# A change to a kernel

A Trainium2 kernel in raw Bass. Each change is traced through the code before it is run; then its result is given, and at the end why.

## The inputs

From the reference program:

~~~python
kernel_name = 'mk_dlrm_tower_d1_rec_r8_f29b60'
~~~

The reference program's inputs, by name, type and shape:

~~~text
r_dense_features: float32 [2048, 128]
ids: int32 [2048, 26]
tbl_0: float32 [1000, 128]
tbl_1: float32 [125000, 128]
tbl_2: float32 [12500, 128]
tbl_3: float32 [1250, 128]
tbl_4: float32 [12500, 128]
tbl_5: float32 [1000, 128]
tbl_6: float32 [1250, 128]
tbl_7: float32 [1000, 128]
tbl_8: float32 [1000, 128]
tbl_9: float32 [1000, 128]
tbl_10: float32 [12500, 128]
tbl_11: float32 [1000, 128]
tbl_12: float32 [1250, 128]
tbl_13: float32 [1250, 128]
tbl_14: float32 [1250, 128]
tbl_15: float32 [1000, 128]
tbl_16: float32 [1000, 128]
tbl_17: float32 [12500, 128]
tbl_18: float32 [1250, 128]
tbl_19: float32 [1250, 128]
tbl_20: float32 [1000, 128]
tbl_21: float32 [1000, 128]
tbl_22: float32 [1250, 128]
tbl_23: float32 [1000, 128]
tbl_24: float32 [1250, 128]
tbl_25: float32 [12500, 128]
W_top1: float32 [607, 512]
b_top1: float32 [512]
W_top2: float32 [512, 256]
b_top2: float32 [256]
W_top3: float32 [256, 1]
~~~

## The kernel

This version passes the check below. Lines that stand in the diff are not repeated here, as marked.

~~~python
from contextlib import ExitStack
import numpy as np
import concourse.bass as bass
from concourse import mybir
F32 = mybir.dt.float32
F32R = mybir.dt.float32r
F16 = mybir.dt.float16
I32 = mybir.dt.int32
ALU = mybir.AluOpType
ACT = mybir.ActivationFunctionType
P = 128
TABLES = 26
# ... lines 13 to 19 stand in the diff
GATHERED_TABLES = [f for f in range(TABLES) if f not in HOT_TABLES]
GATHERED = len(GATHERED_TABLES)
FEATURES = [0] + [1 + f for f in GATHERED_TABLES + HOT_TABLES]
# ... lines 23 to 28 stand in the diff
GROUP = 256
# ... lines 30 to 36 stand in the diff
UNIT_P = UNITS * N // CHUNKS
H1, H2 = 512, 256
H1_CHUNKS, H2_CHUNKS = H1 // P, H2 // P
BLOCK = 4
TILE_BLOCKS = P // BLOCK
# ... lines 42 to 61 stand in the diff
        def sb(name, shape, dtype):
            return ctx.enter_context(nc.sbuf_tensor(name, shape, dtype))
        def ps(name, shape):
            return ctx.enter_context(nc.psum_tensor(name, shape, F32))
        def sem(name):
            return ctx.enter_context(nc.semaphore(name))
        identity_sb = sb("identity_sb", [P, P], F32)
        late_sb = sb("late_sb", [P, HALF], I32)
        w1d_sb = sb("w1d_sb", [P, H1], F32)
        w1d_hi = sb("w1d_hi", [P, H1], F32R)
        w1d_lo = sb("w1d_lo", [P, H1], F32R)
        w1u_hi = sb("w1u_hi", [UNIT_P, CHUNKS, H1], F32R)
        w1u_lo = sb("w1u_lo", [UNIT_P, CHUNKS, H1], F32R)
        w2_hi = sb("w2_hi", [P, H1_CHUNKS, H2], F32R)
        w2_lo = sb("w2_lo", [P, H1_CHUNKS, H2], F32R)
        w3_sb = sb("w3_sb", [P, H2_CHUNKS], F32)
        b1_sb = sb("b1_sb", [P, H1_CHUNKS], F32)
# ... lines 79 to 91 stand in the diff
        dense_hi = sb("dense_hi", [P, BLOCK, GROUP_BLOCKS], F32R)
        dense_lo = sb("dense_lo", [P, BLOCK, GROUP_BLOCKS], F32R)
        hidden1_hi = sb("hidden1_hi", [P, H1_CHUNKS, GROUP], F32R)
        hidden1_lo = sb("hidden1_lo", [P, H1_CHUNKS, GROUP], F32R)
        scratch = sb("scratch", [P, 4, GROUP], F32)
        y_sb = sb("y_sb", [P, TILE_COUNT], F32)
        def by_chunk(at):
            return at.rearrange("p (s c q) -> p s c q", s=BLOCK, c=CHUNKS)
        packed_raw = by_chunk(scratch[0:UNIT_P, 0:CHUNKS, :].rearrange("p c b -> p (c b)"))
        hidden1_raw = scratch[:, 0:2, :]
# ... lines 102 to 112 stand in the diff
        transpose_ps = ps("transpose_ps", [P, 2, PER_BANK, P])
        gram_ps = ps("gram_ps", [P, 2, 512])
        hot_ids_ps = ps("hot_ids_ps", [P, 512])
        hot_ps = ps("hot_ps", [P, 512])
        mlp_ps = ps("mlp_ps", [P, 2, 512])
        weights_loaded = sem("weights_loaded")
        pieces_loaded = sem("pieces_loaded")
        const_loaded = sem("const_loaded")
        late_loaded = sem("late_loaded")
        ids_loaded = [sem(f"ids_loaded{i}") for i in range(SLOTS)]
        gathered = [[sem(f"gathered{i}_{u}") for u in range(TILE_BANKS)] for i in range(TILES)]
        dense_loaded = [sem(f"dense_loaded{i}") for i in range(TILES)]
# ... lines 125 to 131 stand in the diff
        one_hot_ready = sem("one_hot_ready")
        hot_ready = sem("hot_ready")
        hot_copied = sem("hot_copied")
        banks_zeroed = sem("banks_zeroed")
        weights_hi = sem("weights_hi")
        weights_lo = sem("weights_lo")
        w1_summed = sem("w1_summed")
        transposed = sem("transposed")
        embed_copied = sem("embed_copied")
        gram_ready = sem("gram_ready")
        late_copied = sem("late_copied")
        early_copied = sem("early_copied")
        units_stored = sem("units_stored")
        units_packed = sem("units_packed")
        dense_split_hi = sem("dense_split_hi")
        dense_split_lo = sem("dense_split_lo")
        units_hi = sem("units_hi")
        units_lo = sem("units_lo")
        hidden1_split = sem("hidden1_split")
        mlp_ready = sem("mlp_ready")
        mlp_copied = sem("mlp_copied")
        y_stored = sem("y_stored")
        pieces = [(landing[c][0:UNIT_P], w1u_hi[:, c, :], w1u_lo[:, c, :]) for c in range(CHUNKS)]
        pieces.append((scratch[:, :, :], w2_hi[:, :, :], w2_lo[:, :, :]))
        pieces.append((w1d_sb[:, :], w1d_hi[:, :], w1d_lo[:, :]))
        def features(u):
# ... lines 158 to 166 stand in the diff
            return gram_ps[:, i % 2, 0:ROUND_BLOCKS * N].rearrange("p (q m) -> p q m", m=N)[:, :, first:last]
        def unit_slot(buf, r, first, last):
            return units[:, buf, first:last, r * ROUND_BLOCKS:(r + 1) * ROUND_BLOCKS].rearrange("p k q -> p q k")
        block = ctx.enter_context(nc.Block())
        @block.sync
        def _(sp):
            def load_ids(t, slot):
                sp.dma_start(ids_sb[:, slot, :], ids[bass.ds(t * P, P), :]).then_inc(ids_loaded[slot], 16)
            def load_dense(t, t2):
                sp.dma_start(rows[:, t2, 0, :], dense[bass.ds(t * P, P), :]).then_inc(dense_loaded[t2], 16)
# ... lines 177 to 184 stand in the diff
                sp.wait_ge(units_stored, 16 * (g + 1))
                by_row = bounce.rearrange("(s n) x -> s (n x)", s=BLOCK)[:, 0:N * UNITS * GROUP_BLOCKS]
                sp.dma_start(landing.rearrange("p s c q -> p s (c q)"),
                             by_row.rearrange("s (p x) -> p s x", p=UNIT_P)).then_inc(units_packed, 16)
            def group(g, buf, loads=(True, True), last_weights=False, landing=packed_raw):
                for t2 in range(TILES):
                    if loads[0]:
                        sp.wait_ge(transposed, TRANSPOSE_USES * g + TILE_BANKS * (t2 + 1))
                        load_dense(TILES * (g + 1) + t2, t2)
                    if loads[1]:
                        load_ids(TILES * (g + 2) + t2, buf * TILES + t2)
                if last_weights:
                    sp.wait_ge(weights_lo, CHUNKS)
                    sp.dma_start(scratch[:, :, :], w2.rearrange("(c p) h -> p c h", p=P)).then_inc(weights_loaded, 16)
                    sp.dma_start(w1a_sb, w1_again).then_inc(weights_loaded, 16)
                    sp.wait_ge(weights_lo, CHUNKS + 1)
                    sp.wait_ge(w1_summed, 1)
                pack(g, buf, landing)
            load_ids(0, 0)
            sp.dma_start(identity_sb[:, :], identity).then_inc(const_loaded, 16)
            sp.dma_start(row_numbers_sb[:, :], row_numbers).then_inc(const_loaded, 16)
            load_hot_table(0)
            load_hot_table(1)
            for slot in range(1, SLOTS):
                load_ids(slot, slot)
            for t2 in range(TILES):
                load_dense(t2, t2)
# ... lines 212 to 225 stand in the diff
                group(2 * i, 0)
                group(2 * i + 1, 1)
            group(GROUPS - 2, 0, loads=(True, False))
            sp.wait_ge(units_packed, 16 * (GROUPS - 1))
            group(GROUPS - 1, 1, loads=(False, False), landing=last_packed_raw)
            sp.wait_ge(mlp_copied, MLP_USES * GROUPS + 2)
            sp.dma_start(y.rearrange("(t p) c -> t (p c)", p=P), y_rows).then_inc(y_stored, 16)
            sp.wait_ge(y_stored, 16)
        @block.gpsimd
        def _(pool):
            def gather(i, slot, first):
                t2 = slot % TILES
                pool.wait_ge(ids_loaded[slot], 16 * (i + 1))
                for u in range(TILE_BANKS):
                    if not first:
                        pool.wait_ge(transposed, TILE_BANKS * (SLOTS * i + slot - TILES) + u + 1)
                    for f in gathers(u):
                        table = GATHERED_TABLES[f - 1]
# ... lines 244 to 251 stand in the diff
                for slot in range(SLOTS):
                    gather(i, slot, False)
        def next_tile(g, buf, t2):
            return (g, buf, 1) if t2 == 0 else (g + 1, 1 - buf, 0)
        @block.scalar
# ... lines 257 to 265 stand in the diff
                src = mlp_ps[:, m % 2, 0:GROUP]
                if m < H1_CHUNKS:
                    if m >= 2:
                        act.wait_ge(hidden1_split, H1_CHUNKS * g + m - 1)
                    nc.scalar.activation(hidden1_raw[:, m % 2, :], src, ACT.Relu, bias=b1_sb[:, m:m + 1])
                    nc.scalar.activation(hidden1_hi[:, m, :], src, ACT.Relu, bias=b1_sb[:, m:m + 1]).then_inc(mlp_copied, 1)
                elif m < H1_CHUNKS + H2_CHUNKS:
                    c = m - H1_CHUNKS
                    nc.scalar.activation(hidden2[:, c, :].rearrange("p (q s) -> p s q", s=BLOCK),
                                         src.rearrange("p (s q) -> p s q", s=BLOCK),
# ... lines 276 to 286 stand in the diff
            def late_columns(g, buf, r):
                act.wait_ge(gram_ready, ROUNDS * g + r + 1)
# ... lines 289 to 307 stand in the diff
                            mlp_copy(g - 1, 1 - buf, n)
                        elif step == "W" and not mlp_before and n < len(pieces):
# ... lines 310 to 316 stand in the diff
                    act.wait_ge(pieces_loaded, 16 * CHUNKS)
                elif n == CHUNKS:
                    act.wait_ge(weights_loaded, 16 * 6)
                else:
                    act.wait_ge(w1_summed, 1)
                loaded, hi, _ = pieces[n]
                nc.scalar.copy(hi, loaded).then_inc(weights_hi, 1)
            split_hi(0)
            for step, n in [(x[0], int(x[1:])) for x in FIRST_STEPS]:
                if step == "H" and n % 2 == 0 and n // 2 + 1 < HOT:
                    split_hi(n // 2 + 1)
                elif step == "H" and n % 2 == 1:
                    hot_copy(0, n // 2, 0)
                elif step == "Q":
                    embed_copy(0, 0, 0, n)
            group(0, 0, STEPS, False)
            for i in range(GROUPS // 2 - 1):
# ... lines 334 to 340 stand in the diff
            act.wait_ge(mlp_ready, MLP_USES * GROUPS + 1)
            nc.scalar.copy(y_rows, mlp_ps[0:TILE_COUNT, 1, 0:P]).then_inc(mlp_copied, 1)
        @block.vector
        def _(dve):
            def early_columns(g, buf, r):
                dve.wait_ge(late_copied, ROUNDS * g + r + 1)
# ... lines 347 to 370 stand in the diff
                lower(landing, packed_hi[:, :, :, :], packed_lo[:, :, :, :]).then_inc(units_lo, 1)
            def hidden1_lower(g, m):
                dve.wait_ge(mlp_copied, MLP_USES * g + m + 2)
                lower(hidden1_raw[:, m % 2, :], hidden1_hi[:, m, :], hidden1_lo[:, m, :]).then_inc(hidden1_split, 1)
# ... lines 375 to 389 stand in the diff
                            hidden1_lower(g - 1, n)
                        elif step == "W" and not mlp_before and n <= CHUNKS:
                            dve.wait_ge(weights_hi, n + 1)
                            lower(*pieces[n]).then_inc(weights_lo, 1)
                        elif step == "W" and not mlp_before and n == len(pieces):
                            dve.wait_ge(weights_hi, n)
                            lower(*pieces[n - 1]).then_inc(weights_lo, 1)
# ... lines 397 to 421 stand in the diff
        @block.tensor
        def _(pe):
            def transposes(g, buf, t2, u, first=False):
                use = t2 * TILE_BANKS + u
                if u == 0:
                    pe.wait_ge(dense_loaded[t2], 16 * (g + 1))
                pe.wait_ge(gathered[t2][u], 16 * len(gathers(u)) * (g + 1))
                if not (first and use < 2):
                    pe.wait_ge(embed_copied, TRANSPOSE_USES * g + use - 1)
# ... lines 431 to 472 stand in the diff
                return nc.tensor.matmul(out, w[1], x[0], start=False, stop=stop)
            def mlp(g, buf, m):
                out = mlp_ps[:, m % 2, 0:GROUP]
                need = H1_CHUNKS + H2_CHUNKS if m == H1_CHUNKS + H2_CHUNKS else max(m - 1, 0)
                pe.wait_ge(mlp_copied, MLP_USES * g + need + 1)
                if m < H1_CHUNKS:
                    h = slice(m * P, (m + 1) * P)
                    if m == 0:
                        pe.wait_ge(dense_split_lo, g + 1)
                    three_products(out, (w1d_hi[:, h], w1d_lo[:, h]), (dense_hi[:, :, :], dense_lo[:, :, :]), True, False)
                    if m == 0:
                        pe.wait_ge(units_lo, g + 1)
                    for c in range(CHUNKS):
                        last = three_products(out, (w1u_hi[:, c, h], w1u_lo[:, c, h]),
                                              (packed_hi[:, :, c, :], packed_lo[:, :, c, :]), False, c == CHUNKS - 1)
                elif m < H1_CHUNKS + H2_CHUNKS:
                    h = slice((m - H1_CHUNKS) * P, (m - H1_CHUNKS + 1) * P)
                    for c in range(H1_CHUNKS):
                        if m == H1_CHUNKS:
                            pe.wait_ge(hidden1_split, H1_CHUNKS * g + c + 1)
                        last = three_products(out, (w2_hi[:, c, h], w2_lo[:, c, h]),
                                              (hidden1_hi[:, c, :], hidden1_lo[:, c, :]), c == 0, c == H1_CHUNKS - 1)
                else:
                    for t in range(TILES):
                        for c in range(H2_CHUNKS):
                            last = nc.tensor.matmul(out[:, t:t + 1], hidden2[:, c, t * P:(t + 1) * P], w3_sb[:, c:c + 1],
                                                    start=(c == 0), stop=(c == H2_CHUNKS - 1))
                last.then_inc(mlp_ready, 1)
            def group(g, buf, steps, first=False):
                for t2 in range(TILES):
                    for step, n in [(x[0], int(x[1:])) for x in steps[t2]]:
                        if step == "G":
# ... lines 505 to 512 stand in the diff
                            mlp(g - 1, 1 - buf, n)
# ... lines 514 to 523 stand in the diff
            group(0, 0, STEPS, first=True)
            pe.wait_ge(weights_loaded, 16 * 6)
            pe.wait_ge(weights_lo, len(pieces))
            for i in range(GROUPS // 2 - 1):
                group(2 * i + 1, 1, STEPS)
                group(2 * i + 2, 0, STEPS)
            group(GROUPS - 1, 1, LAST_STEPS)
            for m in range(MLP_USES):
                mlp(GROUPS - 1, 1, m)
            pe.wait_ge(mlp_copied, MLP_USES * GROUPS + 1)
            nc.tensor.transpose(mlp_ps[0:TILE_COUNT, 1, 0:P], y_sb[:, :], identity_sb[:, :]).then_inc(mlp_ready, 1)
def unit_rows():
    def pair(i, j):
        i, j = min(i, j), max(i, j)
        return P + i * N - i * (i + 1) // 2 + (j - i - 1)
    seen, rows = set(), -np.ones((N, UNITS), int)
    for k in range(UNITS):
        for n in range(N):
            m = k - 1 if k and k <= n < k + HALF else HALF + k
            row = pair(FEATURES[n], FEATURES[m]) if n != m else -1
            if row not in seen | {-1}:
                seen.add(row)
                rows[n, k] = row
    assert len(seen) == N * (N - 1) // 2
    return rows.reshape(-1)
def by_partition(x):
    return np.ascontiguousarray(x.reshape(-1, P).T)
def kernel(**inputs):
    import concourse.bacc as bacc
    from concourse.bass_utils import run_bass_kernel_spmd
    a = {name: np.asarray(x) for name, x in inputs.items()}
    pairs = P + N * (N - 1) // 2
    w1 = a["W_top1"]
    where = unit_rows()
    w1_units = np.zeros((UNITS * N, H1), w1.dtype)
    w1_units[where >= 0] = w1[where[where >= 0]]
    late = np.zeros((BLOCK, 32, HALF), np.int32)
# ... lines 561 to 567 stand in the diff
        "b1": by_partition(a["b_top1"]), "w2": a["W_top2"], "b2": by_partition(a["b_top2"]), "w3": by_partition(a["W_top3"]),
        "identity": np.eye(P, dtype=np.float32), "late_rows": late.reshape(P, HALF),
    }
    nc = bacc.Bacc("TRN2", target_bir_lowering=False, num_devices=1)
    aps = {n: nc.dram_tensor(n, x.shape, mybir.dt.from_np(x.dtype), kind="ExternalInput").ap() for n, x in given.items()}
    y = nc.dram_tensor("y", (B, 1), F32, kind="ExternalOutput").ap()
    bounce = nc.dram_tensor("bounce", (P, UNITS * GROUP_BLOCKS), F32, kind="Internal").ap()
    tables = [aps.pop(f"table{f}") for f in range(TABLES)]
    dlrm_tower(nc, tables=tables, bounce=bounce, y=y, **aps)
    result = run_bass_kernel_spmd(nc, [given], core_ids=[0])
    return result.results[0]["y"]
~~~

## The check

Each version is built for the chip and then run in the instruction-level simulator with its race detector on. The run must end, and the outputs must be finite and agree with the reference within bounds. A version can fail by a data race, a semaphore race, a deadlock, NaN or inf, wrong values, a read of memory that it has not written, or a refusal by the build. The simulator fills memory that was never written with NaN and refuses most reads of bytes that still belong to an earlier tile.

## Change 1, to the kernel above

~~~diff
--- before.py
+++ after.py
@@ -13,7 +13,7 @@
 N = TABLES + 1
 B = 2048
 HOT_ROWS = 1000
-HOT = 8
+HOT = 10
 ROWS = [1000, 125000, 12500, 1250, 12500, 1000, 1250, 1000, 1000, 1000, 12500, 1000, 1250, 1250, 1250, 1000, 1000,
         12500, 1250, 1250, 1000, 1000, 1250, 1000, 1250, 12500]
 HOT_TABLES = [f for f in range(TABLES) if ROWS[f] == HOT_ROWS][:HOT]
@@ -23,6 +23,7 @@
 HOT_FEATURE = 1 + GATHERED
 HOT_P = 125
 HOT_STEPS = HOT_ROWS // HOT_P
+HOT_CUT = 112
 HALF_STEPS = HOT_STEPS // 2
 LOOKUPS = 2 * HOT
 TILE_COUNT = B // P
@@ -30,7 +31,10 @@
 GROUPS = B // GROUP
 TILES = GROUP // P
 SLOTS = 2 * TILES
-RAW_PLACES = TILES * N // HOT_STEPS
+EMBED_SLOTS = TILES + 1
+SLOT_PLACES = N // HOT_STEPS
+RAW_PLACES = SLOT_PLACES + 1
+RING = 3
 HALF = N // 2
 UNITS = HALF + 1
 CHUNKS = 3
@@ -42,20 +46,22 @@
 GROUP_BLOCKS = GROUP // BLOCK
 ROUND_BLOCKS = 16
 TILE_ROUNDS = TILE_BLOCKS // ROUND_BLOCKS
+PARTS = 2
+PART_BLOCKS = ROUND_BLOCKS // PARTS
 ROUNDS = TILES * TILE_ROUNDS
 PER_BANK = 4
 TILE_BANKS = -(-HOT_FEATURE // PER_BANK)
 TRANSPOSE_USES = TILES * TILE_BANKS
 MLP_USES = H1_CHUNKS + H2_CHUNKS + 1
 STEPS = [
-    "B0 D0 G0 H0 H1 Q0 G1 H2 Q1 H3 S0 Q2 H4 Q3 H5 W0 M0 H6 W1 M1 Q4 M2 H7 W2 M3".split(),
-    "G0 H8 M4 H9 Q0 M5 H10 Q1 H11 M6 H12 Q2 H13 W3 Q3 H14 W4 Q4 H15 W5 G1".split(),
+    "D0 S0 M0 G0 Q0 G1 M1 G2 Q1 W0 M2 G3 H0 M3 H1 Q2 H2 W1 H3 Q3 H4 H5 W2 Q4 H6 H7".split(),
+    "G0 H8 G1 H9 Q0 H10 G2 H11 M4 G3 H12 Q1 H13 W3 M5 H14 Q2 H15 W4 M6 H16 Q3 H17 W5 Q4 H18 H19".split(),
 ]
 LAST_STEPS = [
-    "D0 G0 Q0 G1 Q1 S0 Q2 M0 Q3 M1 Q4".split(),
-    "G0 G1 M2 M3 M4 M5 M6".split(),
+    "D0 S0 M0 G0 Q0 G1 M1 G2 Q1 M2 G3 M3 Q2 M4 M5 Q3 M6 Q4".split(),
+    "G0 G1 G2 G3".split(),
 ]
-FIRST_STEPS = "H0 H1 H2 Q0 H3 H4 H5 Q1 H6 H7 H8 Q2 H9 H10 H11 Q3 H12 H13 Q4 H14 H15".split()
+FIRST_STEPS = "H0 H1 H2 Q0 H3 H4 H5 H6 Q1 H7 H8 H9 H10 Q2 H11 H12 H13 H14 Q3 H15 H16 H17 Q4 H18 H19".split()
 def dlrm_tower(nc, dense, ids, hot_ids, row_numbers, tables, w1_dense, w1_again, w1_units, b1, w2, b2, w3, identity, late_rows, bounce, y):
     ctx = ExitStack()
     with ctx:
@@ -79,13 +85,13 @@
         b2_sb = sb("b2_sb", [P, H2_CHUNKS], F32)
         ids_sb = sb("ids_sb", [P, SLOTS, TABLES], I32)
         rows = sb("rows", [P, TILES, HOT_FEATURE, P], F32)
-        hot_ids_sb = sb("hot_ids_sb", [P, B], F16)
-        selector = sb("selector", [P, HOT], F16)
+        hot_ids_sb = sb("hot_ids_sb", [HOT * GROUPS, GROUP], F16)
+        selector = sb("selector", [HOT * GROUPS, HOT * GROUPS], F16)
         row_numbers_sb = sb("row_numbers_sb", [HOT_P, HOT_STEPS], F32)
         table_hi = sb("table_hi", [HOT_P, HOT, HOT_STEPS, P], F32R)
         table_lo = sb("table_lo", [HOT_P, HOT, HOT_STEPS, P], F32R)
-        one_hot = sb("one_hot", [HOT_P, 2, HALF_STEPS, GROUP], F32R)
-        embed_t = sb("embed_t", [P, SLOTS, P, N], F32)
+        one_hot = sb("one_hot", [HOT_P, RING, HALF_STEPS, GROUP], F32R)
+        embed_t = sb("embed_t", [P, EMBED_SLOTS, P, N], F32)
         units = sb("units", [P, 2, UNITS, GROUP_BLOCKS], F32)
         packed_hi = sb("packed_hi", [UNIT_P, BLOCK, CHUNKS, GROUP_BLOCKS], F32R)
         packed_lo = sb("packed_lo", [UNIT_P, BLOCK, CHUNKS, GROUP_BLOCKS], F32R)
@@ -102,11 +108,10 @@
         last_packed_raw = by_chunk(rows[0:UNIT_P, 0, 0:2 * CHUNKS, :].rearrange("p c d -> p (c d)"))
         hidden2 = scratch[:, 2:4, :]
         y_rows = scratch[0:TILE_COUNT, 0, 0:P]
-        place = embed_t[0:HOT_P, TILES:SLOTS].rearrange("p t b f -> p (t b f)")
-        raw_tables = []
-        for k in range(HOT):
-            at = k % RAW_PLACES * HOT_STEPS * P
-            raw_tables.append(place[:, at:at + HOT_STEPS * P].rearrange("p (j d) -> p j d", d=P))
+        spare = embed_t[0:HOT_P, TILES].rearrange("p b f -> p (b f)")
+        places = [spare[:, at * HOT_STEPS * P:(at + 1) * HOT_STEPS * P] for at in range(SLOT_PLACES)]
+        places.append(scratch[0:HOT_P, :, :].rearrange("p c b -> p (c b)"))
+        raw_tables = [places[k % RAW_PLACES].rearrange("p (j d) -> p j d", d=P) for k in range(HOT)]
         landing = [scratch[:, 0:2, :].rearrange("p c b -> p (c b)"), scratch[:, 2:4, :].rearrange("p c b -> p (c b)"),
                    units[:, 1].rearrange("p k q -> p (k q)")[:, 0:H1]]
         w1a_sb = landing[2]
@@ -125,7 +130,6 @@
         raw_loaded = [sem(f"raw_loaded{k}") for k in range(HOT)]
         hi_split = sem("hi_split")
         lo_split = sem("lo_split")
-        hot_ids_zeroed = sem("hot_ids_zeroed")
         hot_ids_loaded = sem("hot_ids_loaded")
         selector_ready = sem("selector_ready")
         hot_ids_ready = sem("hot_ids_ready")
@@ -158,9 +162,14 @@
             return range(PER_BANK * u, min(HOT_FEATURE, PER_BANK * (u + 1)))
         def gathers(u):
             return [f for f in features(u) if f > 0]
-        def dense_columns(buf):
-            whole = embed_t[:, buf * TILES:(buf + 1) * TILES, :, 0]
-            return whole.rearrange("p t (q s) -> p s t q", s=BLOCK)
+        def embed_slot(g, t2):
+            return (TILES * g + t2) % EMBED_SLOTS
+        def over_group(g, f):
+            first, last = embed_slot(g, 0), embed_slot(g, 1)
+            tiles = slice(first, last + 1) if first < last else slice(first, None, last - first)
+            return embed_t[:, tiles, :, f]
+        def dense_columns(g):
+            return over_group(g, 0).rearrange("p t (q s) -> p s t q", s=BLOCK)
         def by_tile(columns):
             return columns[:, :, :].rearrange("p s (t q) -> p s t q", t=TILES)
         def gram_slot(i, first, last):
@@ -177,8 +186,9 @@
             def load_hot_table(k):
                 if k >= RAW_PLACES:
                     sp.wait_ge(lo_split, k - RAW_PLACES + 1)
-                sp.dma_start(raw_tables[k], tables[HOT_TABLES[k]].rearrange("(p j) d -> p j d", p=HOT_P)).then_inc(
-                    raw_loaded[k], 16)
+                for p in (slice(0, HOT_CUT), slice(HOT_CUT, HOT_P)):
+                    sp.dma_start(raw_tables[k][p],
+                                 tables[HOT_TABLES[k]].rearrange("(p j) d -> p j d", p=HOT_P)[p]).then_inc(raw_loaded[k], 16)
             def pack(g, buf, landing):
                 sp.wait_ge(early_copied, ROUNDS * (g + 1))
                 sp.dma_start(bounce, units[:, buf].rearrange("p k q -> p (k q)")).then_inc(units_stored, 16)
@@ -212,14 +222,15 @@
             sp.dma_start(late_sb[:, :], late_rows).then_inc(late_loaded, 16)
             for k in range(2, min(HOT, RAW_PLACES)):
                 load_hot_table(k)
-            for c in range(CHUNKS):
-                sp.dma_start(pieces[c][0], w1_units.rearrange("(p c) h -> c p h", c=CHUNKS)[c]).then_inc(pieces_loaded, 16)
             sp.dma_start(w1d_sb[:, :], w1_dense).then_inc(weights_loaded, 16)
             sp.dma_start(b1_sb[:, :], b1).then_inc(weights_loaded, 16)
             sp.dma_start(b2_sb[:, :], b2).then_inc(weights_loaded, 16)
             sp.dma_start(w3_sb[:, :], w3).then_inc(weights_loaded, 16)
             for k in range(RAW_PLACES, HOT):
                 load_hot_table(k)
+            sp.wait_ge(lo_split, HOT)
+            for c in range(CHUNKS):
+                sp.dma_start(pieces[c][0], w1_units.rearrange("(p c) h -> c p h", c=CHUNKS)[c]).then_inc(pieces_loaded, 16)
             group(0, 0, last_weights=True)
             group(1, 1)
             for i in range(1, GROUPS // 2 - 1):
@@ -244,8 +255,7 @@
                         nc.gpsimd.indirect_dma_start(
                             rows[:, t2, f, :], None, tables[table],
                             bass.IndirectOffsetOnAxis(ids_sb[:, slot, table:table + 1], 0)).then_inc(gathered[t2][u], 16)
-            pool.wait_ge(hot_ids_zeroed, 1)
-            nc.gpsimd.dma_start(hot_ids_sb[0:HOT, :], hot_ids).then_inc(hot_ids_loaded, 16)
+            nc.gpsimd.dma_start(hot_ids_sb[:, :], hot_ids).then_inc(hot_ids_loaded, 16)
             for slot in range(SLOTS):
                 gather(0, slot, slot < TILES)
             for i in range(1, TILE_COUNT // SLOTS):
@@ -257,9 +267,11 @@
         def _(act):
             def embed_copy(g, buf, t2, u):
                 use = t2 * TILE_BANKS + u
+                if u == 0 and t2 == 1 and g >= 1:
+                    act.wait_ge(dense_split_lo, g)
                 act.wait_ge(transposed, TRANSPOSE_USES * g + use + 1)
                 f = features(u)
-                out = embed_t[:, buf * TILES + t2, :, f[0]:f[-1] + 1].rearrange("p b n -> p n b")
+                out = embed_t[:, embed_slot(g, t2), :, f[0]:f[-1] + 1].rearrange("p b n -> p n b")
                 nc.scalar.copy(out, transpose_ps[:, use % 2, 0:len(f), :]).then_inc(embed_copied, 1)
             def mlp_copy(g, buf, m):
                 act.wait_ge(mlp_ready, MLP_USES * g + m + 1)
@@ -276,11 +288,11 @@
                                          ACT.Relu, bias=b2_sb[:, c:c + 1]).then_inc(mlp_copied, 1)
                 else:
                     nc.scalar.copy(y_sb[:, bass.ds(g * TILES, TILES)], src[:, 0:TILES]).then_inc(mlp_copied, 1)
-            def dense_upper(g, buf):
+            def dense_upper(g):
                 if g >= 1:
                     act.wait_ge(mlp_ready, MLP_USES * (g - 1) + H1_CHUNKS)
                 act.wait_ge(embed_copied, TRANSPOSE_USES * (g + 1))
-                nc.scalar.copy(by_tile(dense_hi), dense_columns(buf)).then_inc(dense_split_hi, 1)
+                nc.scalar.copy(by_tile(dense_hi), dense_columns(g)).then_inc(dense_split_hi, 1)
             def units_upper(g, landing=packed_raw):
                 act.wait_ge(units_packed, 16 * (g + 1))
                 nc.scalar.copy(packed_hi[:, :, :, :], landing).then_inc(units_hi, 1)
@@ -289,19 +301,19 @@
                 nc.scalar.copy(unit_slot(buf, r, 0, UNITS), gram_slot(r, HALF, N)).then_inc(late_copied, 1)
             def hot_copy(g, k, buf):
                 act.wait_ge(hot_ready, LOOKUPS * g + 2 * (k + 1))
-                out = embed_t[:, buf * TILES:(buf + 1) * TILES, :, HOT_FEATURE + k]
+                out = over_group(g, HOT_FEATURE + k)
                 nc.scalar.copy(out, hot_ps[:, 0:GROUP].rearrange("p (t b) -> p t b", t=TILES)).then_inc(hot_copied, 1)
             def group(g, buf, steps, mlp_before=True):
                 for t2 in range(TILES):
                     for step, n in [(x[0], int(x[1:])) for x in steps[t2]]:
-                        if step == "G":
-                            late_columns(g, buf, t2 * TILE_ROUNDS + n)
+                        if step == "G" and n % PARTS == PARTS - 1:
+                            late_columns(g, buf, t2 * TILE_ROUNDS + n // PARTS)
                         elif step == "Q":
                             embed_copy(*next_tile(g, buf, t2), n)
                         elif step == "H" and n % 2 == 1:
                             hot_copy(g + 1, n // 2, 1 - buf)
                         elif step == "D" and mlp_before:
-                            dense_upper(g - 1, 1 - buf)
+                            dense_upper(g - 1)
                         elif step == "S" and mlp_before:
                             units_upper(g - 1)
                         elif step == "M" and mlp_before:
@@ -310,7 +322,7 @@
                             weights_upper(n)
             act.sem_inc(mlp_copied, 1)
             def split_hi(k):
-                act.wait_ge(raw_loaded[k], 16)
+                act.wait_ge(raw_loaded[k], 16 * 2)
                 nc.scalar.copy(table_hi[:, k], raw_tables[k]).then_inc(hi_split, 1)
             def weights_upper(n):
                 if n < CHUNKS:
@@ -334,7 +346,7 @@
                 group(2 * i + 1, 1, STEPS)
                 group(2 * i + 2, 0, STEPS)
             group(GROUPS - 1, 1, LAST_STEPS)
-            dense_upper(GROUPS - 1, 1)
+            dense_upper(GROUPS - 1)
             units_upper(GROUPS - 1, last_packed_raw)
             for m in range(MLP_USES):
                 mlp_copy(GROUPS - 1, 1, m)
@@ -347,24 +359,24 @@
                 rows_taken = late_sb[:, None, :].to_broadcast([P, ROUND_BLOCKS, HALF])
                 nc.vector.copy_predicated(unit_slot(buf, r, 1, UNITS), rows_taken, gram_slot(r, 0, HALF)).then_inc(
                     early_copied, 1)
-            def make_one_hot(g, n, first=False):
+            def make_one_hot(n):
                 k, half = n // 2, n % 2
-                if not first:
-                    dve.wait_ge(hot_ready, LOOKUPS * g + n - 1)
+                if n >= RING:
+                    dve.wait_ge(hot_ready, n - RING + 1)
                 if half == 0:
-                    dve.wait_ge(hot_ids_ready, HOT * g + k + 1)
+                    dve.wait_ge(hot_ids_ready, k + 1)
                 steps = slice(half * HALF_STEPS, (half + 1) * HALF_STEPS)
                 ids_over = hot_ids_ps[0:HOT_P, None, 0:GROUP].to_broadcast([HOT_P, HALF_STEPS, GROUP])
                 numbers_over = row_numbers_sb[:, steps, None].to_broadcast([HOT_P, HALF_STEPS, GROUP])
-                nc.vector.tensor_tensor(one_hot[:, half], ids_over, numbers_over, ALU.is_equal).then_inc(one_hot_ready, 1)
+                nc.vector.tensor_tensor(one_hot[:, n % RING], ids_over, numbers_over, ALU.is_equal).then_inc(one_hot_ready, 1)
             def lower(whole, hi, lo):
                 return nc.vector.tensor_tensor(lo, whole, hi.bitcast(F32), ALU.subtract)
             def split_lo(k):
                 dve.wait_ge(hi_split, k + 1)
                 lower(raw_tables[k], table_hi[:, k], table_lo[:, k]).then_inc(lo_split, 1)
-            def dense_lower(g, buf):
+            def dense_lower(g):
                 dve.wait_ge(dense_split_hi, g + 1)
-                nc.vector.tensor_tensor(by_tile(dense_lo), dense_columns(buf), by_tile(dense_hi).bitcast(F32),
+                nc.vector.tensor_tensor(by_tile(dense_lo), dense_columns(g), by_tile(dense_hi).bitcast(F32),
                                         ALU.subtract).then_inc(dense_split_lo, 1)
             def units_lower(g, landing=packed_raw):
                 dve.wait_ge(units_hi, g + 1)
@@ -375,15 +387,12 @@
             def group(g, buf, steps, mlp_before=True):
                 for t2 in range(TILES):
                     for step, n in [(x[0], int(x[1:])) for x in steps[t2]]:
-                        if step == "G":
-                            early_columns(g, buf, t2 * TILE_ROUNDS + n)
-                        elif step == "B":
-                            make_one_hot(g + 1, 0)
-                            make_one_hot(g + 1, 1)
-                        elif step == "H" and n + 2 < LOOKUPS:
-                            make_one_hot(g + 1, n + 2)
+                        if step == "G" and n % PARTS == PARTS - 1:
+                            early_columns(g, buf, t2 * TILE_ROUNDS + n // PARTS)
+                        elif step == "H" and LOOKUPS * (g + 1) + n + RING < GROUPS * LOOKUPS:
+                            make_one_hot(LOOKUPS * (g + 1) + n + RING)
                         elif step == "D" and mlp_before:
-                            dense_lower(g - 1, 1 - buf)
+                            dense_lower(g - 1)
                         elif step == "S" and mlp_before:
                             units_lower(g - 1)
                         elif step == "M" and mlp_before and n < H1_CHUNKS:
@@ -397,25 +406,25 @@
                         elif step == "W" and not mlp_before:
                             dve.wait_ge(weights_loaded, 16 * 6)
                             nc.vector.tensor_tensor(w1d_sb[:, :], w1d_sb[:, :], w1a_sb, ALU.add).then_inc(w1_summed, 1)
-            nc.vector.memset(hot_ids_sb[:, :], 0.0).then_inc(hot_ids_zeroed, 1)
             nc.vector.memset(gram_ps[:, :, :], 0.0).then_inc(banks_zeroed, 1)
             dve.wait_ge(const_loaded, 16 * 2)
-            nc.vector.tensor_copy(selector[:, :], identity_sb[:, 0:HOT]).then_inc(selector_ready, 1)
-            make_one_hot(0, 0, first=True)
+            nc.vector.tensor_copy(selector[:, :], identity_sb[0:HOT * GROUPS, 0:HOT * GROUPS]).then_inc(selector_ready, 1)
+            make_one_hot(0)
             split_lo(0)
-            make_one_hot(0, 1, first=True)
+            for n in range(1, RING):
+                make_one_hot(n)
             for step, n in [(x[0], int(x[1:])) for x in FIRST_STEPS]:
                 if step == "H" and n % 2 == 0 and n // 2 + 1 < HOT:
                     split_lo(n // 2 + 1)
-                if step == "H" and n + 2 < LOOKUPS:
-                    make_one_hot(0, n + 2)
+                if step == "H":
+                    make_one_hot(n + RING)
             dve.wait_ge(late_loaded, 16)
             group(0, 0, STEPS, False)
             for i in range(GROUPS // 2 - 1):
                 group(2 * i + 1, 1, STEPS)
                 group(2 * i + 2, 0, STEPS)
             group(GROUPS - 1, 1, LAST_STEPS)
-            dense_lower(GROUPS - 1, 1)
+            dense_lower(GROUPS - 1)
             units_lower(GROUPS - 1, last_packed_raw)
             for m in range(H1_CHUNKS):
                 hidden1_lower(GROUPS - 1, m)
@@ -431,42 +440,44 @@
                 for i, f in enumerate(features(u)):
                     last = nc.tensor.transpose(transpose_ps[:, use % 2, i, :], rows[:, t2, f, :], identity_sb[:, :])
                 last.then_inc(transposed, 1)
-            def broadcast_ids(g, k):
-                nc.tensor.matmul(hot_ids_ps[0:HOT_P, 0:GROUP], selector[:, k:k + 1].to_broadcast([P, HOT_P]),
-                                 hot_ids_sb[:, bass.ds(g * GROUP, GROUP)],
+            def broadcast_ids(k):
+                row = k % HOT * GROUPS + k // HOT
+                nc.tensor.matmul(hot_ids_ps[0:HOT_P, 0:GROUP],
+                                 selector[:, row:row + 1].to_broadcast([HOT * GROUPS, HOT_P]), hot_ids_sb[:, :],
                                  start=True, stop=True).then_inc(hot_ids_ready, 1)
-            def look_up(g, n, first=False):
-                k, half = n // 2, n % 2
-                pe.wait_ge(one_hot_ready, LOOKUPS * g + n + 1)
-                if half == 0 and first:
+            def look_up(g, n):
+                k, half = g * HOT + n // 2, n % 2
+                pe.wait_ge(one_hot_ready, 2 * k + half + 1)
+                if half == 0 and g == 0:
                     pe.wait_ge(lo_split, k + 1)
-                if half == 0 and not (first and k == 0):
-                    pe.wait_ge(hot_copied, HOT * g + k)
+                if half == 0 and k >= 1:
+                    pe.wait_ge(hot_copied, k)
+                if half == 1 and k + 1 < GROUPS * HOT:
+                    broadcast_ids(k + 1)
                 for j in range(HALF_STEPS):
                     step = half * HALF_STEPS + j
                     for table in (table_hi, table_lo):
-                        last = nc.tensor.matmul(hot_ps[:, 0:GROUP], table[:, k, step, :], one_hot[:, half, j, :],
+                        last = nc.tensor.matmul(hot_ps[:, 0:GROUP], table[:, k % HOT, step, :],
+                                                one_hot[:, (2 * k + half) % RING, j, :],
                                                 start=(step == 0 and table is table_hi),
                                                 stop=(step == HOT_STEPS - 1 and table is table_lo))
                 last.then_inc(hot_ready, 1)
-                if half == 0 and k + 1 < HOT:
-                    pe.wait_ge(one_hot_ready, LOOKUPS * g + n + 2)
-                    broadcast_ids(g, k + 1)
             def gram(g, buf, t2, n, first):
-                r = t2 * TILE_ROUNDS + n
+                r, part = t2 * TILE_ROUNDS + n // PARTS, n % PARTS
                 if n == 0:
                     done = (t2 + 1) * TILE_BANKS
                     pe.wait_ge(embed_copied, TRANSPOSE_USES * g + done)
                     pe.wait_ge(hot_copied, HOT * (g + 1))
-                if not (first and r < 2):
+                if part == 0 and not (first and r < 2):
                     pe.wait_ge(early_copied, ROUNDS * g + r - 1)
-                slot = buf * TILES + t2
-                for q in range(ROUND_BLOCKS):
+                slot = embed_slot(g, t2)
+                for q in range(part * PART_BLOCKS, (part + 1) * PART_BLOCKS):
                     for s in range(BLOCK):
-                        b = (n * ROUND_BLOCKS + q) * BLOCK + s
+                        b = (n // PARTS * ROUND_BLOCKS + q) * BLOCK + s
                         last = nc.tensor.matmul(gram_ps[32 * s:32 * s + N, r % 2, q * N:(q + 1) * N],
                                                 embed_t[:, slot, b, :], embed_t[:, slot, b, :], start=True, stop=True)
-                last.then_inc(gram_ready, 1)
+                if part == PARTS - 1:
+                    last.then_inc(gram_ready, 1)
             def three_products(out, w, x, start, stop):
                 nc.tensor.matmul(out, w[0], x[0], start=start, stop=False)
                 nc.tensor.matmul(out, w[0], x[1], start=False, stop=False)
@@ -505,8 +516,6 @@
                             gram(g, buf, t2, n, first)
                         elif step == "Q":
                             transposes(*next_tile(g, buf, t2), n)
-                        elif step == "B":
-                            broadcast_ids(g + 1, 0)
                         elif step == "H":
                             look_up(g + 1, n)
                         elif step == "M" and not first:
@@ -514,10 +523,10 @@
             pe.wait_ge(const_loaded, 16 * 2)
             pe.wait_ge(selector_ready, 1)
             pe.wait_ge(hot_ids_loaded, 16)
-            broadcast_ids(0, 0)
+            broadcast_ids(0)
             for step, n in [(x[0], int(x[1:])) for x in FIRST_STEPS]:
                 if step == "H":
-                    look_up(0, n, first=True)
+                    look_up(0, n)
                 else:
                     transposes(0, 0, 0, n, first=True)
             pe.wait_ge(banks_zeroed, 1)
@@ -561,7 +570,7 @@
     for k in range(1, UNITS):
         late[:, k:k + HALF, k - 1] = 1
     given = {
-        "dense": a["r_dense_features"], "ids": a["ids"], "hot_ids": np.ascontiguousarray(a["ids"].T[HOT_TABLES]),
+        "dense": a["r_dense_features"], "ids": a["ids"], "hot_ids": np.ascontiguousarray(a["ids"].T[HOT_TABLES]).reshape(HOT * GROUPS, GROUP),
         "row_numbers": np.arange(HOT_ROWS, dtype=np.float32).reshape(HOT_P, HOT_STEPS),
         **{f"table{f}": a[f"tbl_{f}"] for f in range(TABLES)},
         "w1_dense": np.ascontiguousarray(w1[0:P]), "w1_again": np.ascontiguousarray(w1[pairs:]), "w1_units": w1_units,
~~~

### Trace

1. The diff, in order.
 - HOT goes 8 to 10. HOT_CUT, EMBED_SLOTS=3, SLOT_PLACES=27//8=3, RAW_PLACES=4, RING=3 and PARTS=2 are new.
 - STEPS, LAST_STEPS and FIRST_STEPS are rewritten and the "B" step is gone.
 - `hot_ids_sb` becomes [80, 256], `selector` [80, 80], `one_hot` gets 3 ring places, and `embed_t` goes from 4 slots to 3. Raw tables land in embed slot 2 and in `scratch`.
 - `hot_ids_zeroed` is removed. `embed_slot` and `over_group` are added, and `dense_columns` takes g.
 - Hot tables load in two DMAs (`raw_loaded` reaches 32). The w1 pieces load after `lo_split` reaches 10.
 - ScalarE gains a `dense_split_lo` wait in `embed_copy`.
 - `make_one_hot(n)`, `broadcast_ids(k)` and `look_up` use global indices. `gram` runs in two parts per round.

2. Constants. The 1000-row tables are 0, 5, 7, 8, 9, 11, 15, 16, 20, 21, 23: eleven, so ten can be taken. GATHERED=16, HOT_FEATURE=17, TILE_BANKS=5, LOOKUPS=20, GROUPS=8, ROUNDS=4, and MLP_USES=7 as before.

3. Does SBUF hold it? Bytes per partition:
 - identity 512, late 52, w1d three times 6144, w1u 12288, w2 8192, w3/b1/b2 32, ids 416;
 - rows 17408, hot ids 512, selector 160, row numbers 32, tables 81920, one_hot 12288;
 - embed_t 41472, units 7168, packed 6144, dense 2048, hidden1 8192, scratch 4096, y 64.
 The sum is 209140. The Trainium skill gives about 208 KiB usable, which leaves about 3,700 bytes. PSUM is 2+2+1+1+2 = 8 banks, unchanged.

4. Embed slots: tile T=2g+t2 sits in slot T%3. `hot_copy` for group g+1 writes the slot of tile 2g+3, which is also tile 2g's slot. Can it overwrite tile 2g under the gram? In STEPS, G3 stands before H0 in tile 0, and `hot_copy` waits `hot_ready` from a later TensorE matmul. The skill states that matmuls start and complete in program order, so the gram reads are finished.

5. Feature 0 of group g-1 is read by `dense_upper` and `dense_lower`, while `embed_copy(g, ., 1, 0)` writes the slot of tile 2g-2. `act.wait_ge(dense_split_lo, g)` covers both reads. Tile 2g-1's slot is written later on the same ScalarE queue, behind that wait.

6. `over_group` for g=1 gives first=2, last=0 and `slice(2, None, -2)`, meaning slots 2 and 0 in order. The step is -2·128·27 = -6912 elements. Whether the builder accepts a negative slice is not visible here, so nothing rests on it.

7. Raw tables: places 0 to 2 fill 3·1024 of embed slot 2's 3456 words, and place 3 is all of `scratch`. Reuse waits `lo_split, k - RAW_PLACES + 1`. The pieces that land in `scratch` wait `lo_split, HOT`. First writes to slot 2 by `hot_copy(1, ...)` follow TensorE's lookups of group 0, which waited on `lo_split`. No overlap.

8. hot_ids: the DMA now fills all 80 rows, so the removed memset and its wait protect nothing. `selector` is copied from identity rows 0 to 79. The row for k is `k % HOT * GROUPS + k // HOT`, which matches the host reshape: k=20 gives row 2, table 0 of group 2.

9. The one-hot chain. `make_one_hot(n)` waits `hot_ready, n - RING + 1`, and on even n also `hot_ids_ready, k + 1` with k=n//2. The only increments are in `broadcast_ids`: number 0 before the lookups, and number k+1 inside `look_up` when half is 1. So even n needs TensorE to have entered lookup n-1.
 In FIRST_STEPS, VectorE step H n makes n+3. H1 makes 4, which needs broadcast 2, issued in lookup 3. Lookup 3 needs `one_hot_ready` 4, and `make_one_hot(3)` ran at H0. Lookup 2 needs `lo_split` 2 from VectorE's H0 and `hot_copied` 1 from ScalarE's H1. This moves.

10. The end of FIRST_STEPS: H19 makes 22, k=11, which needs `hot_ids_ready` 12. Broadcast 11 is issued in lookup 21, TensorE's H1 of `group(0, ...)`. Does anything TensorE meets before that H1 depend on VectorE beyond H19?
 There "M" is skipped because first is true. Rounds 0 and 1 skip the `early_copied` wait. H0 and H1 need one-hots 20 and 21, already made. ScalarE's W0 waits for pieces whose gate, `lo_split` 10, is met. So this first crossing succeeds.

11. The same crossing one group later. VectorE's `group(0, 0, STEPS, False)` ends with H19, where `LOOKUPS * (g + 1) + n + RING` = 20+19+3 = 42, below 160. `make_one_hot(42)` has k=21 and half=0, so it waits `hot_ids_ready` ≥ 22.
 At the end of TensorE's group 0 the last lookup is (1, 19), k=19, which issued broadcast 20. The count is therefore 21. Broadcast 21 comes from `look_up(2, 1)`, step H1 of TensorE's group 1.

12. TensorE's group 1 uses STEPS[0]: "D0 S0 M0 G0 Q0 ... G3 H0 M3 H1". The waits before the group, `weights_loaded` and `weights_lo` of 5, can be met, since W5 precedes H18 on VectorE. M0 calls `mlp(0, 0, 0)`, which has `if m == 0: pe.wait_ge(dense_split_lo, g + 1)`, that is ≥ 1.
 The only increment is in `dense_lower`. It runs on VectorE at D0 with `mlp_before`, first in `group(1, 1, STEPS)`; group 0 skips D. That D0 stands after the blocked H19 in VectorE's program.

13. Can another path break this? `hot_ids_ready` has no other source. TensorE's instructions are in order, so lookup 41 and its broadcast cannot pass M0's wait. ScalarE's `dense_upper(0)` can run, but it only raises `dense_split_hi`. VectorE waits for TensorE's H1, and TensorE waits for VectorE's D0. The cycle is closed and does not depend on timing.
 The old code made the first one-hots of the next group at "B0", behind its own broadcast in the same group, so it did not cross a group boundary.

14. Remaining places: `gram` waits `early_copied` only on part 0, and part 1 writes the same bank in the same round, so that is sound. Ring reuse 3 behind `hot_ready` is sound. Neither changes the cycle.

15. Forecast: the builder's acceptance of the backward slice is the only earlier uncertainty. The cycle in steps 11 to 13 is met on every schedule, at the start of group 1, before any output is stored. The run should stop in a deadlock.

Verdict before the run: it deadlocks (chance of passing: 3 in 100).

### Result

The version deadlocked.

~~~text
DeadlockException: Deadlock detected!
simulate(): machine quiescent with 41 timeline(s) still parked — deadlock:
  core 0 I-1149: parked on SemWait { wait: SyncWait { sync_type: semaphore, id: 154, ant_name: Some("mlp_ready"), wait_mode: sem_ge_imm, wait_value: Some(1), wait_reg: None }, receive_overhead_ns: 8 }
  core 0 I-114: parked on SemWait { wait: SyncWait { sync_type: semaphore, id: 142, ant_name: Some("transposed"), wait_mode: sem_ge_imm, wait_value: Some(20), wait_reg: None }, receive_overhead_ns: 0 }
  core 0 I-1808: parked on SemWait { wait: SyncWait { sync_type: semaphore, id: 134, ant_name: Some("hot_ids_ready"), wait_mode: sem_ge_imm, wait_value: Some(22), wait_reg: None }, receive_overhead_ns: 7 }
[cut]
~~~

## Trying a fix

Steps 11 to 13 found it: I-1808's `hot_ids_ready` ≥ 22 is `make_one_hot(42)`; `mlp_ready` ≥ 1 follows. The lead must end before the next group's broadcast. Also, the new STEPS put M5 and M6 after the last G3, so `pack` can overwrite `hidden2` in `scratch`; it needs `mlp_copied`.

~~~diff
--- before.py
+++ after.py
@@ -194,4 +194,5 @@
                 sp.dma_start(bounce, units[:, buf].rearrange("p k q -> p (k q)")).then_inc(units_stored, 16)
                 sp.wait_ge(units_stored, 16 * (g + 1))
+                sp.wait_ge(mlp_copied, MLP_USES * g + 1)
                 by_row = bounce.rearrange("(s n) x -> s (n x)", s=BLOCK)[:, 0:N * UNITS * GROUP_BLOCKS]
                 sp.dma_start(landing.rearrange("p s c q -> p s (c q)"),
@@ -390,6 +391,6 @@
                         if step == "G" and n % PARTS == PARTS - 1:
                             early_columns(g, buf, t2 * TILE_ROUNDS + n // PARTS)
-                        elif step == "H" and LOOKUPS * (g + 1) + n + RING < GROUPS * LOOKUPS:
-                            make_one_hot(LOOKUPS * (g + 1) + n + RING)
+                        elif step == "H" and LOOKUPS * (g + 1) + n + RING - 1 < GROUPS * LOOKUPS:
+                            make_one_hot(LOOKUPS * (g + 1) + n + RING - 1)
                         elif step == "D" and mlp_before:
                             dense_lower(g - 1)
@@ -412,5 +413,5 @@
             make_one_hot(0)
             split_lo(0)
-            for n in range(1, RING):
+            for n in range(1, RING - 1):
                 make_one_hot(n)
             for step, n in [(x[0], int(x[1:])) for x in FIRST_STEPS]:
@@ -418,5 +419,5 @@
                     split_lo(n // 2 + 1)
                 if step == "H":
-                    make_one_hot(n + RING)
+                    make_one_hot(n + RING - 1)
             dve.wait_ge(late_loaded, 16)
             group(0, 0, STEPS, False)
~~~

H19 now makes 41, which is odd and needs no broadcast; 42 moves to H0 of group 1, behind D0, and lookups 40 and 41 already have their one-hots. Numbers stay consecutive, and the three ring places remain. The `pack` wait counts every earlier group's seven copies plus the initial one; M6 precedes the S0 that needs this pack, so no cycle arises. The remaining risk is a race in the reordered schedule. Chance of passing: 82 in 100.

The patched version passed the check.

The run confirms the two mends together: the deadlock is gone and the outputs agree; the patched version was not run on a chip. The patch cures the cycle and keeps three ring places, but gives up the lead of three one-hots. The `pack` wait was not run alone, so no run shows what the `scratch` overlap does by itself. In the last group that wait is more than needed: `landing=last_packed_raw` lies in `rows`.

## Why change 1 failed

The rule comes from the code: a semaphore wait ends only when its increments arrive, and VectorE and TensorE each work through their own program in order. The earlier passing kernel made a group's first one-hots at "B0" and guarded the rest with `n + 2 < LOOKUPS`, so no lead crossed into the next group. A chip would hang too: these are real waits, and the Trainium skill's hang page lists unsatisfiable waits as a cause.

The trace in hindsight. The forecast was right, for the right cause; steps 11 to 13 decided it and recount correctly. Step 1 lists `RAW_PLACES` among the new names, but the earlier kernel already had it, at 2·27//8 = 6; its formula changed, and with it its value.

Step 14, on the remaining places, missed the overlap of `packed_raw` with `hidden2`: chunk 2 of `scratch` belongs to both, and no wait in the failing version's `pack` holds the landing back until M6 has read it. In the earlier kernel, G1 closed tile 1 after M6, so `early_copied` gave that order. The deadlock came before any such landing could show, and no run tested this fault alone. The patched version orders the landing behind `mlp_copied`.

Step 6's doubt about the backward slice is settled: the build accepted it, and the patched version keeps it. The total of step 3, 209140 bytes, fits.

To carry over. When a producer's lookahead is lengthened past a group boundary, compute the index that each step near the boundary now reaches, the group's last step included. Find which step of the other engine raises the semaphore that it waits for, and check that no wait before that step needs, directly or through a third engine, anything that the waiting engine does only after its own wait.
